# A change to a kernel

A Trainium2 kernel in Tile for eight cores. Each change is traced through the code before it is run; then its result is given, and at the end why.

## The inputs

From the reference program:

~~~python
kernel_name = 'mk_vit_tower_d1_tok_img1024_r4_a5115e'
~~~

The reference program's inputs, by name, type and shape, before any split over the cores:

~~~text
x: bfloat16 [64, 3, 96, 96]
L0_tok_W: bfloat16 [256, 768]
L0_tok_b: bfloat16 [256]
L0_attn_wq: bfloat16 [256, 256]
L0_attn_bq: bfloat16 [256]
L0_attn_wk: bfloat16 [256, 256]
L0_attn_bk: bfloat16 [256]
L0_attn_wv: bfloat16 [256, 256]
L0_attn_bv: bfloat16 [256]
L0_attn_wo: bfloat16 [256, 256]
L0_attn_bo: bfloat16 [256]
L0_attn_gamma: bfloat16 [256]
L0_attn_beta: bfloat16 [256]
L0_ffn_gate_w: bfloat16 [256, 8]
L0_ffn_w1: bfloat16 [8, 256, 1024]
L0_ffn_w2: bfloat16 [8, 1024, 256]
~~~

## The kernel

This version passes the check below.

~~~python
import numpy as np
import ml_dtypes
import concourse.bass as bass
import concourse.tile as tile
from concourse import mybir
from concourse.libnrt import ArmIdentity
from concourse.replica_groups import get_dma_mask_from_physical
ACT = mybir.ActivationFunctionType
ALU = mybir.AluOpType
AX = mybir.AxisListType
BF = mybir.dt.bfloat16
F16 = mybir.dt.float16
F32 = mybir.dt.float32
def input_shard_spec():
    return {"x": (("core_a", "core_b", "hbm"), None, None, None)}
def _consts():
    eye = np.eye(128, dtype=np.float32)
    nsel = np.zeros((128, 128), np.float32)
    kmask = np.zeros((128, 1), np.float32)
    pmask = np.zeros((128, 2), np.float32)
    for p in range(128):
        pmask[p, 1 - (p // 16) % 2] = -1e30
    dmask = np.zeros((128, 288), np.float32)
    for b in range(2):
        nsel[64 * b:64 * b + 36, 64 * b:64 * b + 64] = -1.0
        kmask[64 * b + 36:64 * b + 64] = -1e30
        dmask[64 * b:64 * b + 36] = np.repeat(np.eye(36), 8, axis=1)
    esel = np.zeros((128, 64), np.float32)
    for p in range(4):
        for d in range(16):
            esel[32 * p + 16 + d, 16 * p + d] = 1.0
    iota = np.broadcast_to(np.arange(1, 19, dtype=np.float32), (72, 18))
    dm = np.zeros((72, 2, 72), np.float32)
    for t in range(72):
        dm[t, t // 36, t] = 1.0
    om = np.zeros((1, 2, 72), np.float32)
    om[0, 0, 36:] = -1.0
    om[0, 1, :36] = -1.0
    off = np.zeros((64, 1), np.float32)
    off[32:] = 9.0
    rsum = np.zeros((64, 32), np.float32)
    for i in range(2):
        rsum[32 * i:32 * i + 32] = np.eye(32)
    return eye, nsel, kmask, pmask, dmask, esel, iota, dm.reshape(72, 144), om.reshape(1, 144), off, rsum
def kernel(tc, ins, outs):
    nc = tc.nc
    out = outs[0]
    x = ins["x"]
    eye, nsel_n, kmask_n, pmask_n, dmask_n, esel_n, iota_n, dm_n, om_n, off_n, rsum_n = _consts()
    bfn, hn = ml_dtypes.bfloat16, np.float16
    V, A, G, T = nc.vector, nc.scalar, nc.gpsimd, nc.tensor
    with (
        tc.tile_pool(name="sb", bufs=1) as sb,
        tc.tile_pool(name="wk", bufs=4) as wk,
    ):
        pool = []
        def newpool(name):
            if pool:
                endpool()
            cm = tc.tile_pool(name=name, bufs=1, space=bass.MemoryType.PSUM)
            pool.append(cm)
            pool.append(cm.__enter__())
            pool.reverse()
        def endpool():
            pool.pop().__exit__(None, None, None)
            pool.pop()
        def pO(shape, dt=F32, name="po"):
            return pool[0].tile(shape, dt, name=name, tag="O", bufs=7)
        def pP(shape, dt=F32, name="pp"):
            return pool[0].tile(shape, dt, name=name, tag="P", bufs=4)
        def pA(shape, dt=F32, name="pa"):
            return pool[0].tile(shape, dt, name=name, tag="A", bufs=3)
        def pB(shape, dt=F32, name="pb"):
            return pool[0].tile(shape, dt, name=name, tag="B", bufs=2)
        def const(arr, dt, name):
            t = sb.tile(list(arr.shape), dt, name=name)
            d = nc.inline_tensor(np.ascontiguousarray(arr), name="c_" + name)
            return t, d
        newpool("ps1")
        def load(arr, dt, name, eng):
            t, d = const(arr, dt, name)
            eng.dma_start(out=t[:], in_=d[:])
            return t
        A.add_instruction(mybir.InstLoadActFuncSet(name=nc.get_next_instruction_name(), act_func_set_id=6, ins=[], outs=[]))
        xp = sb.tile([96, 3, 768], BF, name="xp")
        Wsb = sb.tile([128, 2, 768], BF, name="Wsb")
        Wv = ins["L0_tok_W"].rearrange("(k p) f -> p k f", p=128)
        xv = [x[:, c].rearrange("b (g y) w -> b g (y w)", y=8) for c in range(3)]
        nc.sync.dma_start(out=xp[:, 0], in_=xv[0])
        nc.scalar.dma_start(out=xp[:, 1], in_=xv[1])
        idb = load(eye.astype(bfn), BF, "idb", nc.sync)
        nc.scalar.dma_start(out=xp[:, 2], in_=xv[2])
        nc.sync.dma_start(out=Wsb[:, :, 0:384], in_=Wv[:, :, 0:384])
        nc.scalar.dma_start(out=Wsb[:, :, 384:768], in_=Wv[:, :, 384:768])
        btok = sb.tile([1, 256], BF, name="btok")
        nc.sync.dma_start(out=btok[:], in_=ins["L0_tok_b"][:].unsqueeze(0))
        brow = sb.tile([36, 4, 32], BF, name="brow")
        V.memset(brow[:], 0.0)
        for s, o16, nm in ((0, 0, "bq"), (1, 0, "bk"), (1, 16, "bv")):
            nc.sync.dma_start(out=brow[32 * s:32 * s + 4, :, o16:o16 + 16], in_=ins["L0_attn_" + nm].rearrange("(g j d) -> g j d", g=4, j=4))
        wqr = sb.tile([128, 2, 256], BF, name="wqr")
        wkr = sb.tile([128, 2, 256], BF, name="wkr")
        wvr = sb.tile([128, 2, 256], BF, name="wvr")
        nc.sync.dma_start(out=wkr[:], in_=ins["L0_attn_wk"].rearrange("(k p) n -> p k n", p=128))
        nc.sync.dma_start(out=wvr[:], in_=ins["L0_attn_wv"].rearrange("(k p) n -> p k n", p=128))
        nc.sync.dma_start(out=wqr[:], in_=ins["L0_attn_wq"].rearrange("(k p) n -> p k n", p=128))
        rep = {}
        for nm in ("bo", "gamma", "beta"):
            rep[nm] = sb.tile([72, 256], BF, name="rep_" + nm)
            nc.sync.dma_start(out=rep[nm][:], in_=ins["L0_attn_" + nm][:].partition_broadcast(72))
        esel = load(esel_n.astype(hn), F16, "esel", nc.sync)
        nsel = load(nsel_n.astype(bfn), BF, "nsel", nc.sync)
        pmask = load(pmask_n, F32, "pmask", nc.sync)
        kmask = load(kmask_n, F32, "kmask", nc.sync)
        dmask = load(dmask_n.astype(bfn), BF, "dmask", nc.sync)
        wor = sb.tile([128, 8, 256], BF, name="wor")
        for p in range(4):
            nc.sync.dma_start(out=wor[32 * p:32 * p + 32], in_=ins["L0_attn_wo"].rearrange("(j r) n -> r j n", r=32))
        gw = sb.tile([128, 2, 8], BF, name="gw")
        nc.sync.dma_start(out=gw[:], in_=ins["L0_ffn_gate_w"].rearrange("(k p) n -> p k n", p=128))
        dm = load(dm_n, F32, "dm", nc.sync)
        om = load(om_n, F32, "om", nc.sync)
        iota = load(iota_n.astype(np.float32), F32, "iota", nc.sync)
        off = load(off_n, F32, "off", nc.sync)
        rsum = load(rsum_n.astype(hn), F16, "rsum", nc.sync)
        w1 = sb.tile([128, 8, 2, 1024], BF, name="w1")
        w2 = sb.tile([128, 8, 8, 256], BF, name="w2")
        for e in range(8):
            nc.sync.dma_start(out=w1[:, e], in_=ins["L0_ffn_w1"][e].rearrange("(k p) h -> p k h", p=128))
        for e in range(8):
            nc.sync.dma_start(out=w2[:, e], in_=ins["L0_ffn_w2"][e].rearrange("(k p) c -> p k c", p=128))
        wm = sb.tile([128, 512], BF, name="wm")
        V.memset(wm[:], 0.0)
        wz = [sb.tile([128, 128], BF, name=f"wz{i}") for i in range(2)]
        for i in range(2):
            G.memset(wz[i][:], 0.0)
        ones = sb.tile([1, 72], BF, name="ones")
        V.memset(ones[:], 1.0)
        onef = sb.tile([1, 32], F32, name="onef")
        V.memset(onef[:], 1.0)
        eps = sb.tile([72, 1], F32, name="eps")
        V.memset(eps[:], 1e-5)
        QC = sb.tile([128, 1184], F16, name="QC")
        KC = sb.tile([128, 1184], F16, name="KC")
        V.memset(QC[:, 1152:1184], 0.0)
        V.memset(KC[:, 1152:1184], 0.0)
        V2 = sb.tile([128, 16, 4, 2, 16], F16, name="V2")
        ones2 = sb.tile([128, 32], F16, name="ones2")
        V.memset(ones2[:], 1.0)
        mx = [sb.tile([128, 4, 8], BF, name=f"mx{i}") for i in range(2)]
        R = [sb.tile([128, 4, 36, 8], BF, name=f"R{i}") for i in range(2)]
        m9 = sb.tile([64, 16], F32, name="m9")
        G.memset(m9[:], -5.0)
        idh = sb.tile([128, 128], F16, name="idh")
        G.tensor_copy(out=idh[:], in_=idb[:])
        wq = sb.tile([128, 2, 16, 32], BF, name="wq")
        G.memset(wq[:, :, :, 16:32], 0.0)
        wkv = sb.tile([128, 2, 16, 32], BF, name="wkv")
        for k in range(2):
            G.tensor_copy(out=wkv[:, k, :, 0:16], in_=wkr[:, k].rearrange("p (j d) -> p j d", d=16))
            G.tensor_copy(out=wkv[:, k, :, 16:32], in_=wvr[:, k].rearrange("p (j d) -> p j d", d=16))
            G.tensor_copy(out=wq[:, k, :, 0:16], in_=wqr[:, k].rearrange("p (j d) -> p j d", d=16))
        Sel = sb.tile([72, 4, 8, 32], F16, name="Sel")
        SelA = sb.tile([72, 3, 8, 64], F16, name="SelA")
        SelB = sb.tile([72, 8, 32], F16, name="SelB")
        hT = [sb.tile([128, 8 * 72 + 16], BF, name=f"hT{e}") for e in range(8)]
        wps = pool[0].tile([128, 512], F32, name="wps", tag="W", bufs=1)
        def warm(n, t=wps, w=512, l=wm):
            for _ in range(n):
                T.matmul(t[:, 0:w], lhsT=l[:, 0:128], rhs=wm[:, 0:w], start=True, stop=True)
        warm(4)
        xT = sb.tile([128, 6, 288], BF, name="xT")
        xr = sb.tile([96, 3, 6, 128], BF, name="xr")
        WT = sb.tile([128, 6, 256], BF, name="WT")
        def xtr(c):
            V.tensor_copy(out=xr[:, c].rearrange("q g (y w) -> q y g w", w=16), in_=xp[:, c].rearrange("q (y g w) -> q y g w", g=6, w=16))
            t = pO([128, 6, 96], BF, name="xtp")
            for g in range(6):
                T.transpose(out=t[:, g, :], in_=xr[:, c, g, :], identity=idb[0:96, 0:96])
            (V.tensor_copy if c == 2 else A.copy)(xT[:, c * 2:c * 2 + 2, :].rearrange("p y (b g) -> p g b y", g=6), t[:].rearrange("p g (b y) -> p g b y", y=2))
        def wtr(half):
            t = pO([128, 3, 256], BF, name="wtp")
            for f in range(3):
                for k in range(2):
                    T.transpose(out=t[:, f, k * 128:(k + 1) * 128],
                                in_=Wsb[:, k, (half * 3 + f) * 128:(half * 3 + f + 1) * 128], identity=idb[:])
            (V.tensor_copy if half == 0 else A.copy)(WT[:, half * 3:half * 3 + 3, :], t[:])
        xtr(0)
        xtr(1)
        xtr(2)
        wtr(0)
        wtr(1)
        xn = sb.tile([72, 4, 256], F16, name="xn")
        xnb = sb.tile([72, 4, 256], F16, name="xnb")
        hs = sb.tile([72, 4, 256], F32, name="hs")
        hb = sb.tile([72, 4, 256], F32, name="hb")
        def stats(src, name):
            st = wk.tile([72, 6], F32, name="st", tag="st")
            V.bn_stats(out=st[:], in_=src)
            mv = wk.tile([72, 2], F32, name="mv", tag="mv")
            V.bn_aggr(out=mv[:], in_=st[:])
            lv = wk.tile([72, 1], F32, name="lv", tag="lv")
            A.activation(lv[:], mv[:, 1:2], ACT.Ln, bias=eps[:])
            rs = wk.tile([72, 1], F32, name="rs", tag="rs")
            A.activation(rs[:], lv[:], ACT.Exp, scale=-0.5)
            return mv, rs
        xnT = sb.tile([128, 2, 288], F16, name="xnT")
        hps = []
        def embed(p):
            hp = pO([72, 256], name="hp")
            o = hp[:]
            T.matmul(o, lhsT=ones[:], rhs=btok[:], start=True, stop=False)
            for f in range(6):
                T.matmul(o, lhsT=xT[:, f, p * 72:p * 72 + 72], rhs=WT[:, f, :], start=False, stop=(f == 5))
            mv, rs = stats(o, "1")
            V.tensor_scalar(out=xn[:, p], in0=o, scalar1=mv[:, 0:1], scalar2=rs[:], op0=ALU.subtract, op1=ALU.mult)
            A.copy(hs[:, p], o)
            G.tensor_tensor(out=xnb[:, p], in0=xn[:, p], in1=rep["bo"][:], op=ALU.add)
            G.tensor_tensor(out=hb[:, p], in0=hs[:, p], in1=rep["beta"][:], op=ALU.add)
        xtt = {}
        def xntr(p):
            if p % 2 == 0:
                xtt[0] = pO([128, 2, 2, 72], F16, name="xntp")
            t = xtt[0][:, p % 2]
            for k in range(2):
                T.transpose(out=t[:, k], in_=xn[:, p, k * 128:(k + 1) * 128], identity=idh[0:72, 0:72])
            (V.tensor_copy if p < 2 else A.copy)(xnT[:, :, p * 72:p * 72 + 72], t)
        embed(0)
        embed(1)
        embed(2)
        embed(3)
        G.memset(Sel[:], 0.0)
        G.memset(SelA[:], 0.0)
        G.memset(SelB[:], 0.0)
        for e in range(8):
            G.memset(hT[e][:, 576:592], 0.0)
        bcol = sb.tile([128, 2, 4], F32, name="bcol")
        bt = pO([128, 36], BF, name="bt")
        T.transpose(out=bt[:], in_=brow[:].rearrange("g j r -> g (j r)"), identity=idb[0:36, 0:36])
        V.tensor_copy(out=bcol[:, 0], in_=bt[:, 0:4])
        V.tensor_copy(out=bcol[:, 1], in_=bt[:, 32:36])
        for p in range(4):
            xntr(p)
            warm(2 if p < 3 else 0)
        QK1 = [sb.tile([128, 4, 288], F16, name=f"QK1_{s}") for s in range(2)]
        for g in range(4):
            for s, w in ((0, wq), (1, wkv)):
                t = pO([128, 288], name="qk1")
                for k in range(2):
                    T.matmul(t[:], lhsT=w[:, k, 4 * g:4 * g + 4, :].rearrange("f j r -> f (j r)"), rhs=xnT[:, k, :],
                             start=(k == 0), stop=(k == 1))
                if s == 0:
                    V.tensor_scalar(out=QK1[s][:, g, :], in0=t[:], scalar1=bcol[:, s, g:g + 1], scalar2=None, op0=ALU.add)
                else:
                    A.activation(QK1[s][:, g, :], t[:], ACT.Identity, bias=bcol[:, s, g:g + 1])
        for jj in range(4):
            for s, dst in ((0, QC), (1, KC)):
                t = pO([128, 4, 72], name="qk2")
                for p in range(4):
                    T.matmul(t[32 * p:32 * p + 32], lhsT=idh[:, 32 * jj:32 * jj + 32], rhs=QK1[s][:, :, p * 72:p * 72 + 72],
                             start=True, stop=True)
                (V.tensor_copy if s == 0 else A.copy)(
                    dst[:, 0:1152].rearrange("r (t g j) -> r j g t", g=4, j=4)[:, jj], t[:])
        newpool("ps2")
        ctxT = sb.tile([128, 576], F16, name="ctxT")
        PTs = [sb.tile([128, 2, 8, 36], F16, name=f"PT{i}") for i in range(4)]
        tS, tT = {}, {}
        def spots(i):
            for hh in range(8):
                for ab in range(2):
                    for p in range(4):
                        yield hh, ab, p, i * 576 + (hh * 2 + ab) * 36
        def two(name):
            return [pP([128, 2, 512], name=name) for _ in range(2)]
        def doS(i):
            S = tS[i] = two("S")
            for hh, ab, p, c0 in spots(i):
                T.matmul(S[p // 2][64 * ab:64 * ab + 64, p % 2, hh * 36:hh * 36 + 36],
                         lhsT=QC[32 * p:32 * p + 16, c0:c0 + 64], rhs=KC[32 * p:32 * p + 16, c0:c0 + 36], start=True, stop=True)
        def doMax(i):
            S = tS[i]
            for g in range(2):
                V.tensor_reduce(out=mx[i][:, 2 * g:2 * g + 2, :], in_=S[g][:, :, 0:288].rearrange("q p (h k) -> q p h k", k=36),
                                op=ALU.max, axis=AX.X)
        def doR(i):
            for g in range(2):
                V.tensor_tensor(out=R[i][:, 2 * g:2 * g + 2], in0=mx[i][:, 2 * g:2 * g + 2, :].unsqueeze(2).to_broadcast([128, 2, 36, 8]),
                                in1=dmask[:].rearrange("p (q h) -> p q h", h=8).unsqueeze(1).to_broadcast([128, 2, 36, 8]), op=ALU.mult)
        def doST(i):
            ST = tT[i] = tT[i] if i in tT else two("ST")
            for hh, ab, p, c0 in spots(i):
                T.matmul(ST[p // 2][64 * ab:64 * ab + 64, p % 2, hh * 36:hh * 36 + 36],
                         lhsT=KC[32 * p:32 * p + 16, c0:c0 + 64], rhs=QC[32 * p:32 * p + 16, c0:c0 + 36],
                         start=(hh == 0), stop=False, skip_group_check=True)
        def doN(i):
            ST = tT[i]
            for p in range(4):
                T.matmul(ST[p // 2][:, p % 2, 0:288], lhsT=nsel[:], rhs=R[i][:, p].rearrange("q k h -> q h k"),
                         start=False, stop=True, skip_group_check=True)
            for g in range(2):
                A.activation(PTs[2 * i + g][:].rearrange("k p h q -> k p (h q)"), ST[g][:, :, 0:288], ACT.Exp, scale=0.25, bias=kmask[:])
        def doAV(i):
            N, D = two("C")
            for ab in range(2):
                for p in range(4):
                    T.matmul(D[32 * p:32 * p + 32, ab, 0:288], lhsT=ones2[64 * ab:64 * ab + 36, :],
                             rhs=PTs[2 * i + p // 2][64 * ab:64 * ab + 36, p % 2].rearrange("k h q -> k (h q)"), start=True, stop=True)
            for hh in range(8):
                for ab in range(2):
                    for p in range(4):
                        T.matmul(N[32 * p:32 * p + 32, ab, hh * 36:hh * 36 + 36],
                                 lhsT=V2[64 * ab:64 * ab + 36, i * 8 + hh, p].rearrange("k b d -> k (b d)"),
                                 rhs=PTs[2 * i + p // 2][64 * ab:64 * ab + 36, p % 2, hh, :], start=True, stop=True)
            rc = wk.tile([128, 2, 288], F32, name="rc", tag="rc", bufs=2)
            A.activation(rc[:], D[:, :, 0:288], ACT.Ln)
            tp = []
            for par in range(2):
                rp = wk.tile([128, 2, 144], F32, name="rp", tag="rp", bufs=4)
                A.activation(rp[:], rc[:, :, par:288:2], ACT.Exp, scale=-1.0, bias=pmask[:, par:par + 1])
                t = wk.tile([128, 2, 144], F16, name="tp", tag="tp", bufs=4)
                V.tensor_tensor(out=t[:], in0=N[:, :, par:288:2], in1=rp[:], op=ALU.mult)
                tp.append(t)
            V.tensor_tensor(out=ctxT[:, i * 288:i * 288 + 288].rearrange("r (h b c) -> r b h c", h=8, b=2),
                            in0=tp[0][:].rearrange("r b (h c) -> r b h c", h=8), in1=tp[1][:].rearrange("r b (h c) -> r b h c", h=8), op=ALU.add)
        def doV(banks, n0):
            for n, (bk, cnt) in enumerate(banks):
                for m in range(cnt):
                    h8 = n0 + 3 * n + m
                    for ab in range(2):
                        c0 = (h8 * 2 + ab) * 36
                        T.matmul(bk[64 * ab:64 * ab + 64, m * 64:m * 64 + 64], lhsT=KC[:, c0:c0 + 64], rhs=esel[:], start=True, stop=True)
                h0 = n0 + 3 * n
                A.copy(V2[:, h0:h0 + cnt], bk[:, 0:64 * cnt].rearrange("k (h p d) -> k h p d", h=cnt, p=4)
                       .unsqueeze(3).to_broadcast([128, cnt, 4, 2, 16]))
        def spare(tiles):
            return [t[:, b, 288:480] for t in tiles for b in range(2)]
        doS(0)
        doMax(0)
        tT[0] = two("ST")
        doV([(b, 3) for b in spare(tT[0])], 0)
        doST(0)
        doR(0)
        doS(1)
        doN(0)
        doMax(1)
        doR(1)
        sp1 = spare(tS[1])
        doV([(sp1[0], 3), (sp1[1], 1)], 12)
        doST(1)
        doN(1)
        doAV(0)
        doAV(1)
        opt = [pP([72, 2, 512], name="ops") for _ in range(2)]
        ops = [opt[p // 2][:, p % 2, 0:256] for p in range(4)]
        for p in range(4):
            T.matmul(ops[p], lhsT=idh[0:72, 0:72], rhs=xnb[:, p], start=True, stop=False, skip_group_check=True)
        h2 = sb.tile([72, 4, 256], F32, name="h2")
        x2 = sb.tile([72, 4, 256], F16, name="x2")
        x2T = sb.tile([128, 2, 288], F16, name="x2T")
        ctv = ctxT[:].rearrange("r (t j) -> r j t", j=8)
        for j in range(8):
            for p in range(4):
                T.matmul(ops[p], lhsT=ctv[32 * p:32 * p + 32, j, :], rhs=wor[32 * p:32 * p + 32, j, :],
                         start=False, stop=(j == 7), skip_group_check=True)
        def col(nm):
            return sb.tile([72, 4], F32, name=nm)
        def bstats(src, mv):
            st = wk.tile([72, 6], F32, name="st", tag="st")
            V.bn_stats(out=st[:], in_=src)
            V.bn_aggr(out=mv, in_=st[:])
        def rsq(mv, rs, lv, p0, n):
            A.activation(lv[:, p0:p0 + n], mv[:, p0:p0 + n, 1], ACT.Ln, bias=eps[:])
            A.activation(rs[:, p0:p0 + n], lv[:, p0:p0 + n], ACT.Exp, scale=-0.5)
        mvA = sb.tile([72, 4, 2], F32, name="mvA")
        mvB = sb.tile([72, 4, 2], F32, name="mvB")
        lvA, rsA, lvB, rsB, nmA, nmB = (col(n) for n in ("lvA", "rsA", "lvB", "rsB", "nmA", "nmB"))
        t1 = sb.tile([72, 4, 256], F32, name="t1")
        def nmr(nm, mv, rs, p):
            V.scalar_tensor_tensor(out=nm[:, p:p + 1], in0=mv[:, p, 0:1], scalar=-1.0, in1=rs[:, p:p + 1], op0=ALU.mult, op1=ALU.mult)
        def lnT(p):
            V.scalar_tensor_tensor(out=t1[:, p], in0=ops[p], scalar=mvA[:, p, 0:1], in1=rep["gamma"][:], op0=ALU.subtract, op1=ALU.mult)
        def lnH(p):
            V.scalar_tensor_tensor(out=h2[:, p], in0=t1[:, p], scalar=rsA[:, p:p + 1], in1=hb[:, p], op0=ALU.mult, op1=ALU.add)
            bstats(h2[:, p], mvB[:, p])
        ngm = col("ngm")
        gs = col("gs")
        ge = sb.tile([72, 4, 8], F32, name="ge")
        def lnX(p, act):
            if act:
                nmr(nmB, mvB, rsB, p)
                A.activation(x2[:, p], h2[:, p], ACT.Identity, scale=rsB[:, p:p + 1], bias=nmB[:, p:p + 1])
            else:
                V.tensor_scalar(out=x2[:, p], in0=h2[:, p], scalar1=mvB[:, p, 0:1], scalar2=rsB[:, p:p + 1], op0=ALU.subtract, op1=ALU.mult)
        def lnG(p):
            xpt = pP([128, 2, 72], F16, name="x2tp")
            sct = pP([72, 8], F32, name="sc")
            for k in range(2):
                T.transpose(out=xpt[:, k], in_=x2[:, p, k * 128:(k + 1) * 128], identity=idh[0:72, 0:72])
            V.tensor_copy(out=x2T[:, :, p * 72:p * 72 + 72], in_=xpt[:])
            for k in range(2):
                T.matmul(sct[:], lhsT=x2T[:, k, p * 72:p * 72 + 72], rhs=gw[:, k, :], start=(k == 0), stop=(k == 1))
            V.tensor_reduce(out=ngm[:, p:p + 1], in_=sct[:], op=ALU.max, axis=AX.X, negate=True)
            A.activation(ge[:, p], sct[:], ACT.Exp, bias=ngm[:, p:p + 1], accum_out=gs[:, p:p + 1])
        for p in range(4):
            bstats(ops[p], mvA[:, p])
        rsq(mvA, rsA, lvA, 0, 4)
        for p in (2, 3, 1):
            lnT(p)
        nmr(nmA, mvA, rsA, 0)
        A.activation(t1[:, 0], ops[0], ACT.Identity, scale=rsA[:, 0:1], bias=nmA[:, 0:1])
        G.tensor_tensor(out=t1[:, 0], in0=t1[:, 0], in1=rep["gamma"][:], op=ALU.mult)
        G.tensor_tensor(out=h2[:, 0], in0=t1[:, 0], in1=hb[:, 0], op=ALU.add)
        lnH(2)
        lnH(3)
        rsq(mvB, rsB, lvB, 2, 2)
        lnH(1)
        lnX(2, False)
        lnX(3, False)
        bstats(h2[:, 0], mvB[:, 0])
        rsq(mvB, rsB, lvB, 0, 2)
        lnG(2)
        lnG(3)
        lnX(1, False)
        lnX(0, True)
        lnG(1)
        lnG(0)
        h2a = sb.tile([108, 2, 256], F32, name="h2a")
        nc.sync.dma_start(out=h2a[36:108, 1], in_=h2[:, 2])
        nc.sync.dma_start(out=h2a[0:72, 0], in_=h2[:, 0])
        nc.sync.dma_start(out=h2a[72:108, 0], in_=h2[0:36, 1])
        nc.sync.dma_start(out=h2a[0:36, 1], in_=h2[36:72, 1])
        newpool("ps3")
        ptt = pA([128, 2, 512], name="pt")
        pt = ptt[0:64, 0, 0:72]
        for i in range(2):
            T.matmul(pt[32 * i:32 * i + 32], lhsT=onef[:], rhs=om[:, i * 72:i * 72 + 72], start=True, stop=False, skip_group_check=True)
        wt = pA([128, 2, 512], name="wt")
        dmy = sb.tile([72, 1], F32, name="dmy")
        A.activation(dmy[:], ge[:, 0, 0:1], ACT.Gelu)
        V.reciprocal(out=gs[:], in_=gs[:])
        pr = sb.tile([72, 4, 8], F32, name="pr")
        V.tensor_tensor(out=pr[:], in0=ge[:], in1=gs[:].unsqueeze(2).to_broadcast([72, 4, 8]), op=ALU.mult)
        for i in range(2):
            T.matmul(pt[32 * i:32 * i + 32], lhsT=pr[:].rearrange("t p e -> t (p e)"), rhs=dm[:, i * 72:i * 72 + 72],
                     start=False, stop=True, skip_group_check=True)
        G.tensor_copy(out=wz[0][0:72, 0:32], in_=pr[:].rearrange("t p e -> t (p e)"))
        warm(10, wt[:, 0], 256, wz[0])
        m8 = sb.tile([64, 8], F32, name="m8")
        V.max(out=m8[:], in_=pt)
        wr = sb.tile([64, 72], F32, name="wr")
        V.match_replace(out=wr[:], in_to_replace=m8[:], in_values=pt, imm_value=-2.0)
        V.max(out=m9[:, 8:16], in_=wr[:])
        wr2 = sb.tile([64, 72], F32, name="wr2")
        V.match_replace(out=wr2[:], in_to_replace=m9[:, 1:9], in_values=wr[:], imm_value=-2.0)
        selm = sb.tile([64, 72], F32, name="selm")
        V.tensor_scalar(out=selm[:], in0=wr2[:], scalar1=-1.5, scalar2=None, op0=ALU.is_lt)
        cum = sb.tile([64, 72], F32, name="cum")
        V.tensor_tensor_scan(out=cum[:], data0=selm[:], data1=selm[:], initial=off[:], op0=ALU.add, op1=ALU.max)
        code = sb.tile([64, 72], F16, name="code")
        V.tensor_tensor(out=code[:], in0=cum[:], in1=selm[:], op=ALU.mult)
        G.tensor_copy(out=wz[1][0:64, 0:8], in_=code[:, 0:8])
        cd = pB([72, 4, 8], name="cd")
        T.matmul(cd[:].rearrange("t p e -> t (p e)"), lhsT=code[:], rhs=rsum[:], start=True, stop=True)
        warm(2, wt[:, 1], 256, wz[1])
        xin = [[sb.tile([128, 4, 72], F16, name=f"xin{q}{ch}") for ch in range(2)] for q in range(2)]
        for q in range(2):
            for hf in range(2):
                V.tensor_tensor(out=Sel[:, hf * 2:hf * 2 + 2, q * 4:q * 4 + 4, 0:18],
                                in0=cd[:, hf * 2:hf * 2 + 2, q * 4:q * 4 + 4].unsqueeze(3).to_broadcast([72, 2, 4, 18]),
                                in1=iota[:].unsqueeze(1).unsqueeze(1).to_broadcast([72, 2, 4, 18]), op=ALU.is_equal)
            ts = [pA([128, 2, 512], name="xinp")[:, 0], pB([128, 512], name="xinp")]
            for ch in range(2):
                for p in range(4):
                    T.matmul(ts[ch][:, p * 72:p * 72 + 72], lhsT=x2[:, p, ch * 128:(ch + 1) * 128],
                             rhs=Sel[:, p, q * 4:q * 4 + 4, 0:18], start=True, stop=True)
            for ch in range(2):
                (V.tensor_copy if ch == 1 else A.copy)(
                    xin[q][ch][:].rearrange("c e (p s) -> c p e s", s=18),
                    ts[ch][:, 0:288].rearrange("c (p e s) -> c p e s", p=4, s=18))
            for p in range(4):
                dst = SelA[:, p, q * 4:q * 4 + 4, 18 * p:18 * p + 18] if p < 3 else SelB[:, q * 4:q * 4 + 4, 0:18]
                G.tensor_tensor(out=dst, in0=Sel[:, p, q * 4:q * 4 + 4, 0:18],
                                in1=pr[:, p, q * 4:q * 4 + 4].unsqueeze(2).to_broadcast([72, 4, 18]), op=ALU.mult)
        ysA = [sb.tile([128, 256], BF, name=f"ysA{m}") for m in range(4)]
        ysB = [sb.tile([128, 128], BF, name=f"ysB{i}") for i in range(4)]
        mineA = [sb.tile([108, 256], BF, name=f"mineA{g}") for g in range(2)]
        mineB = sb.tile([72, 256], BF, name="mineB")
        everyA = sb.tile([108, 7, 2, 256], BF, name="everyA")
        everyB = sb.tile([72, 7, 256], BF, name="everyB")
        def ffn1(e):
            t = pA([128, 2, 512], name="l1")
            for k8 in range(8):
                for k in range(2):
                    T.matmul(t[:, k8 // 4, (k8 % 4) * 72:(k8 % 4) * 72 + 72], lhsT=w1[:, e, k, k8 * 128:(k8 + 1) * 128],
                             rhs=xin[e // 4][k][:, e % 4, :], start=(k == 0), stop=(k == 1))
            A.activation(hT[e][:, 0:576].rearrange("p (b c) -> p b c", b=2), t[:, :, 0:288], ACT.Gelu)
        def ffn2A(m):
            y = pB([128, 256], name="y")
            for k8 in range(8):
                for e2 in range(2):
                    e = 2 * m + e2
                    T.matmul(y[64 * e2:64 * e2 + 64, :], lhsT=hT[e][:, k8 * 72:k8 * 72 + 64],
                             rhs=w2[:, e, k8, :], start=(k8 == 0), stop=(k8 == 7), skip_group_check=True)
            V.tensor_copy(out=ysA[m][:], in_=y[:])
        yB = []
        def ffn2B(q, ks):
            if ks[0] == 0:
                yB.append(pB([128, 256], name="y"))
            y = yB[q]
            for k8 in ks:
                for e4 in range(4):
                    e = q * 4 + e4
                    T.matmul(y[32 * e4:32 * e4 + 32, :], lhsT=hT[e][:, k8 * 72 + 54:k8 * 72 + 86],
                             rhs=w2[:, e, k8, :], start=(k8 == 0), stop=(k8 == 7), skip_group_check=True)
            if ks[-1] == 7:
                for i in range(2):
                    V.tensor_copy(out=ysB[2 * q + i][:], in_=y[:, 128 * i:128 * i + 128])
        SWT = sb.tile([128, 14, 72], F16, name="SWT")
        def swt():
            swp = pB([128, 14, 72], F16, name="swp")
            for m in range(4):
                for p in range(3):
                    T.transpose(out=swp[:, 3 * m + p, :], in_=SelA[:, p, 2 * m:2 * m + 2, :].rearrange("t e s -> t (e s)"), identity=idh[0:72, 0:72])
            for q in range(2):
                T.transpose(out=swp[:, 12 + q, :], in_=SelB[:, q * 4:q * 4 + 4, :].rearrange("t e s -> t (e s)"), identity=idh[0:72, 0:72])
            V.tensor_copy(out=SWT[:], in_=swp[:])
        fo = []
        def combA(ms):
            for m in ms:
                for g in range(2):
                    if m == 0:
                        fo.append(pA([108, 2, 512], name="fo")[:, 0, 0:256])
                    T.matmul(fo[g], lhsT=SWT[:, 3 * m:3 * m + 3, :].rearrange("s p t -> s (p t)")[:, 108 * g:108 * g + 108], rhs=ysA[m][:],
                             start=(m == 0), stop=(m == 3), skip_group_check=True)
            if ms[-1] == 3:
                for g in range(2):
                    V.tensor_tensor(out=mineA[g][:], in0=fo[g], in1=h2a[:, g], op=ALU.add)
        def combB(q):
            for i in range(2):
                T.matmul(foB[:, i, 0:128], lhsT=SWT[:, 12 + q, :], rhs=ysB[2 * q + i][:], start=(q == 0), stop=(q == 1), skip_group_check=True)
        for e in range(4):
            ffn1(e)
        ffn2A(0)
        ffn1(4)
        ffn1(5)
        ffn2A(1)
        ffn1(6)
        ffn1(7)
        swt()
        ffn2A(2)
        combA([0, 1])
        ffn2A(3)
        combA([2])
        ffn2B(0, range(4))
        combA([3])
        ffn2B(0, range(4, 8))
        ffn2B(1, range(8))
        foB = pA([72, 2, 512], name="foB")
        combB(0)
        combB(1)
        V.tensor_tensor(out=mineB[:].rearrange("t (i c) -> t i c", i=2), in0=foB[:, :, 0:128], in1=h2[:, 3].rearrange("t (i c) -> t i c", i=2), op=ALU.add)
        endpool()
        ov = out.rearrange("(r b) t c -> r (b t) c", r=8)
        parts = [(everyA[:, :, g], mineA[g][:], ov[:, 108 * g:108 * g + 108, :].rearrange("r q c -> q r c")) for g in range(2)]
        parts.append((everyB[:], mineB[:], ov[:, 216:288, :].rearrange("r q c -> q r c")))
        peers = {int(a.logical): a.pa for a in (ArmIdentity(k, n=128) for k in range(128))}
        with tc.collective(replica_groups=[list(range(8))], shared_outs=[everyA[:], everyB[:]], sems=3) as cc:
            for arm in tc.SwitchCoreId([mybir.EngineType.Pool, mybir.EngineType.SP], n=128):
                rank = arm.logical % 8
                if rank == 0:
                    cc.wait_entry_barrier(synchronizes=[everyA[:], everyB[:]])
                    inc = sum(bin(get_dma_mask_from_physical(peers[arm.logical + r].phys, arm.pa.phys)).count("1") for r in range(1, 8))
                    for sem, (ev, mn, o) in zip(cc.sems, parts):
                        cc.wait_inc(sem, inc, acquire=[ev])
                        nc.sync.dma_start(out=o[:, 0], in_=mn)
                        nc.sync.dma_start(out=o[:, 1:8], in_=ev)
                else:
                    to = peers[arm.logical - rank]
                    for sem, (ev, mn, o) in zip(cc.sems, parts):
                        cc.remote_dma(ev[:, rank - 1], mn, remote_sem=sem, pid=to.pnc, routing_id=to.rid,
                                      dma_engine_mask=get_dma_mask_from_physical(arm.pa.phys, to.phys))
~~~

## The check

Each version is built for the chip and then run in the instruction-level simulator with its race detector on. The run must end, and the outputs must be finite and agree with the reference within bounds. A version can fail by a data race, a semaphore race, a deadlock, NaN or inf, wrong values, a read of memory that it has not written, or a refusal by the build. The simulator fills memory that was never written with NaN and refuses most reads of bytes that still belong to an earlier tile. Tile gives a tile its slot at its first write; tiles of one tag take their slots in the order in which the code first writes them, while other ready work may be reordered; a deadlock over slots is found when the kernel is built.

## Change 1, to the kernel above

~~~diff
--- before.py
+++ after.py
@@ -98,6 +98,10 @@
         V.memset(brow[:], 0.0)
         for s, o16, nm in ((0, 0, "bq"), (1, 0, "bk"), (1, 16, "bv")):
             nc.sync.dma_start(out=brow[32 * s:32 * s + 4, :, o16:o16 + 16], in_=ins["L0_attn_" + nm].rearrange("(g j d) -> g j d", g=4, j=4))
+        won = sb.tile([128, 2, 256], BF, name="won")
+        nc.sync.dma_start(out=won[:], in_=ins["L0_attn_wo"].rearrange("(k p) n -> p k n", p=128))
+        gw = sb.tile([128, 2, 8], BF, name="gw")
+        nc.sync.dma_start(out=gw[:], in_=ins["L0_ffn_gate_w"].rearrange("(k p) n -> p k n", p=128))
         wqr = sb.tile([128, 2, 256], BF, name="wqr")
         wkr = sb.tile([128, 2, 256], BF, name="wkr")
         wvr = sb.tile([128, 2, 256], BF, name="wvr")
@@ -105,19 +109,14 @@
         nc.sync.dma_start(out=wvr[:], in_=ins["L0_attn_wv"].rearrange("(k p) n -> p k n", p=128))
         nc.sync.dma_start(out=wqr[:], in_=ins["L0_attn_wq"].rearrange("(k p) n -> p k n", p=128))
         rep = {}
-        for nm in ("bo", "gamma", "beta"):
-            rep[nm] = sb.tile([72, 256], BF, name="rep_" + nm)
-            nc.sync.dma_start(out=rep[nm][:], in_=ins["L0_attn_" + nm][:].partition_broadcast(72))
+        for nm, n, src in (("bo", 72, "L0_attn_bo"), ("gamma", 128, "L0_attn_gamma"), ("beta", 72, "L0_attn_beta"), ("btok", 72, "L0_tok_b")):
+            rep[nm] = sb.tile([n, 256], BF, name="rep_" + nm)
+            nc.sync.dma_start(out=rep[nm][:], in_=ins[src][:].partition_broadcast(n))
         esel = load(esel_n.astype(hn), F16, "esel", nc.sync)
         nsel = load(nsel_n.astype(bfn), BF, "nsel", nc.sync)
         pmask = load(pmask_n, F32, "pmask", nc.sync)
         kmask = load(kmask_n, F32, "kmask", nc.sync)
         dmask = load(dmask_n.astype(bfn), BF, "dmask", nc.sync)
-        wor = sb.tile([128, 8, 256], BF, name="wor")
-        for p in range(4):
-            nc.sync.dma_start(out=wor[32 * p:32 * p + 32], in_=ins["L0_attn_wo"].rearrange("(j r) n -> r j n", r=32))
-        gw = sb.tile([128, 2, 8], BF, name="gw")
-        nc.sync.dma_start(out=gw[:], in_=ins["L0_ffn_gate_w"].rearrange("(k p) n -> p k n", p=128))
         dm = load(dm_n, F32, "dm", nc.sync)
         om = load(om_n, F32, "om", nc.sync)
         iota = load(iota_n.astype(np.float32), F32, "iota", nc.sync)
@@ -125,14 +124,30 @@
         rsum = load(rsum_n.astype(hn), F16, "rsum", nc.sync)
         w1 = sb.tile([128, 8, 2, 1024], BF, name="w1")
         w2 = sb.tile([128, 8, 8, 256], BF, name="w2")
-        for e in range(8):
+        W2 = sb.tile([128, 2, 521], F16, name="W2")
+        wor = sb.tile([128, 8, 521], F16, name="wor")
+        wdr = tc.tile_pool(name="dr", bufs=1, space=bass.MemoryType.DRAM)
+        wdram = wdr.__enter__().tile([256, 521], F16, name="wdram")
+        def load1(e):
             nc.sync.dma_start(out=w1[:, e], in_=ins["L0_ffn_w1"][e].rearrange("(k p) h -> p k h", p=128))
-        for e in range(8):
-            nc.sync.dma_start(out=w2[:, e], in_=ins["L0_ffn_w2"][e].rearrange("(k p) c -> p k c", p=128))
+        load1(0)
+        load1(1)
+        def load2():
+            nc.sync.dma_start(out=wdram[:].rearrange("(k p) n -> p k n", p=128), in_=W2[:])
+            for p in range(4):
+                nc.sync.dma_start(out=wor[32 * p:32 * p + 32], in_=wdram[:].rearrange("(j r) n -> r j n", r=32))
+            for e in range(2, 8):
+                load1(e)
+            for e in range(8):
+                nc.sync.dma_start(out=w2[:, e], in_=ins["L0_ffn_w2"][e].rearrange("(k p) c -> p k c", p=128))
         wm = sb.tile([128, 512], BF, name="wm")
         V.memset(wm[:], 0.0)
-        wz = [sb.tile([128, 128], BF, name=f"wz{i}") for i in range(2)]
-        for i in range(2):
+        o256 = sb.tile([128, 128], BF, name="o256")
+        G.memset(o256[:], 1.0 / 256)
+        gwx = sb.tile([128, 2, 9], F16, name="gwx")
+        G.memset(gwx[:], 1.0 / 256)
+        wz = [sb.tile([128, 128], BF, name=f"wz{i}") for i in range(3)]
+        for i in range(3):
             G.memset(wz[i][:], 0.0)
         ones = sb.tile([1, 72], BF, name="ones")
         V.memset(ones[:], 1.0)
@@ -169,6 +184,60 @@
             for _ in range(n):
                 T.matmul(t[:, 0:w], lhsT=l[:, 0:128], rhs=wm[:, 0:w], start=True, stop=True)
         warm(4)
+        jk = [sb.tile([128, 256], BF, name=f"jk{i}") for i in range(2)]
+        wmean = sb.tile([128, 2], F32, name="wmean")
+        bmean = sb.tile([72, 1], F32, name="bmean")
+        boc = sb.tile([72, 256], F16, name="boc")
+        bb = sb.tile([72, 256], F16, name="bb")
+        def wprep():
+            for k in range(2):
+                A.activation(jk[0][:], won[:, k], ACT.Identity, scale=1.0 / 256, accum_out=wmean[:, k:k + 1])
+            A.activation(jk[0][0:72], rep["bo"][:], ACT.Identity, scale=1.0 / 256, accum_out=bmean[:])
+            G.tensor_tensor(out=boc[:], in0=rep["bo"][:], in1=bmean[:].to_broadcast([72, 256]), op=ALU.subtract)
+            G.tensor_tensor(out=W2[:, :, 0:256], in0=won[:], in1=wmean[:].unsqueeze(2).to_broadcast([128, 2, 256]), op=ALU.subtract)
+            G.tensor_tensor(out=W2[:, :, 256:512], in0=W2[:, :, 0:256], in1=rep["gamma"][:].unsqueeze(1).to_broadcast([128, 2, 256]), op=ALU.mult)
+            G.tensor_tensor(out=bb[:], in0=rep["beta"][:], in1=rep["btok"][:], op=ALU.add)
+        gxg = sb.tile([128, 2, 9], F16, name="gxg")
+        S1 = sb.tile([72, 4, 9], F32, name="S1")
+        cT = sb.tile([128, 2, 2, 72], F16, name="cT")
+        def gprep():
+            gm = pO([128, 8], name="gm")
+            for k in range(2):
+                T.matmul(gm[:], lhsT=o256[:], rhs=gw[:, k, :], start=(k == 0), stop=(k == 1))
+            V.tensor_tensor(out=gwx[:, :, 0:8], in0=gw[:], in1=gm[:].unsqueeze(1).to_broadcast([128, 2, 8]), op=ALU.subtract)
+            wg = pO([128, 6, 9], name="wgp")
+            for f in range(6):
+                for k in range(2):
+                    T.matmul(wg[:, f, :], lhsT=Wsb[:, k, f * 128:(f + 1) * 128], rhs=gwx[:, k, :], start=(k == 0), stop=(k == 1))
+            wgs = sb.tile([128, 6, 9], F16, name="wgs")
+            V.tensor_copy(out=wgs[:], in_=wg[:])
+            gt = pO([128, 2, 72], BF, name="gtp")
+            for k in range(2):
+                T.transpose(out=gt[:, k], in_=rep["gamma"][0:72, k * 128:(k + 1) * 128], identity=idb[0:72, 0:72])
+            V.tensor_tensor(out=gxg[:], in0=gwx[:], in1=gt[:, :, 0:1].to_broadcast([128, 2, 9]), op=ALU.mult)
+            ct = pO([128, 2, 2, 72], F16, name="ctp")
+            for i, v in enumerate((boc, bb)):
+                for k in range(2):
+                    T.transpose(out=ct[:, i, k], in_=v[:, k * 128:(k + 1) * 128], identity=idh[0:72, 0:72])
+            A.copy(cT[:], ct[:])
+            s1 = pO([72, 4, 9], name="s1p")
+            for p in range(4):
+                for k in range(2):
+                    T.matmul(s1[:, p, :], lhsT=cT[:, 1, k, :], rhs=gwx[:, k, :], start=(k == 0), stop=False)
+                for f in range(6):
+                    T.matmul(s1[:, p, :], lhsT=xT[:, f, p * 72:p * 72 + 72], rhs=wgs[:, f, :], start=False, stop=(f == 5))
+            V.tensor_copy(out=S1[:], in_=s1[:])
+            wt_ = pO([128, 2, 256], F16, name="wotp")
+            for k in range(2):
+                for n in range(2):
+                    T.transpose(out=wt_[:, n, k * 128:(k + 1) * 128], in_=W2[:, k, 256 + n * 128:256 + (n + 1) * 128], identity=idh[:])
+            wts = sb.tile([128, 2, 256], F16, name="wts")
+            A.copy(wts[:], wt_[:])
+            wog = pO([128, 2, 9], name="wogp")
+            for k in range(2):
+                for n in range(2):
+                    T.matmul(wog[:, k, :], lhsT=wts[:, n, k * 128:(k + 1) * 128], rhs=gwx[:, n, :], start=(n == 0), stop=(n == 1))
+            V.tensor_copy(out=W2[:, :, 512:521], in_=wog[:])
         xT = sb.tile([128, 6, 288], BF, name="xT")
         xr = sb.tile([96, 3, 6, 128], BF, name="xr")
         WT = sb.tile([128, 6, 256], BF, name="WT")
@@ -185,6 +254,7 @@
                     T.transpose(out=t[:, f, k * 128:(k + 1) * 128],
                                 in_=Wsb[:, k, (half * 3 + f) * 128:(half * 3 + f + 1) * 128], identity=idb[:])
             (V.tensor_copy if half == 0 else A.copy)(WT[:, half * 3:half * 3 + 3, :], t[:])
+        wprep()
         xtr(0)
         xtr(1)
         xtr(2)
@@ -215,7 +285,7 @@
             mv, rs = stats(o, "1")
             V.tensor_scalar(out=xn[:, p], in0=o, scalar1=mv[:, 0:1], scalar2=rs[:], op0=ALU.subtract, op1=ALU.mult)
             A.copy(hs[:, p], o)
-            G.tensor_tensor(out=xnb[:, p], in0=xn[:, p], in1=rep["bo"][:], op=ALU.add)
+            G.tensor_tensor(out=xnb[:, p], in0=xn[:, p], in1=boc[:], op=ALU.add)
             G.tensor_tensor(out=hb[:, p], in0=hs[:, p], in1=rep["beta"][:], op=ALU.add)
         xtt = {}
         def xntr(p):
@@ -229,6 +299,9 @@
         embed(1)
         embed(2)
         embed(3)
+        xng = sb.tile([72, 4, 256], F16, name="xng")
+        for p in range(4):
+            G.tensor_tensor(out=xng[:, p], in0=xnb[:, p], in1=rep["gamma"][0:72], op=ALU.mult)
         G.memset(Sel[:], 0.0)
         G.memset(SelA[:], 0.0)
         G.memset(SelB[:], 0.0)
@@ -242,6 +315,8 @@
         for p in range(4):
             xntr(p)
             warm(2 if p < 3 else 0)
+        gprep()
+        load2()
         QK1 = [sb.tile([128, 4, 288], F16, name=f"QK1_{s}") for s in range(2)]
         for g in range(4):
             for s, w in ((0, wq), (1, wkv)):
@@ -350,99 +425,93 @@
         doN(1)
         doAV(0)
         doAV(1)
-        opt = [pP([72, 2, 512], name="ops") for _ in range(2)]
-        ops = [opt[p // 2][:, p % 2, 0:256] for p in range(4)]
+        opt = [pP([128, 2, 512], name="ops") for _ in range(2)]
+        ops = [opt[p // 2][0:72, p % 2, 0:256] for p in range(4)]
+        G.tensor_copy(out=wz[2][:, 0:8], in_=PTs[3][:, 0, 0, 0:8])
+        warm(9, opt[0][:, 0], 256, wz[2])
         for p in range(4):
             T.matmul(ops[p], lhsT=idh[0:72, 0:72], rhs=xnb[:, p], start=True, stop=False, skip_group_check=True)
         h2 = sb.tile([72, 4, 256], F32, name="h2")
         x2 = sb.tile([72, 4, 256], F16, name="x2")
-        x2T = sb.tile([128, 2, 288], F16, name="x2T")
         ctv = ctxT[:].rearrange("r (t j) -> r j t", j=8)
         for j in range(8):
             for p in range(4):
-                T.matmul(ops[p], lhsT=ctv[32 * p:32 * p + 32, j, :], rhs=wor[32 * p:32 * p + 32, j, :],
+                T.matmul(ops[p], lhsT=ctv[32 * p:32 * p + 32, j, :], rhs=wor[32 * p:32 * p + 32, j, 0:256],
                          start=False, stop=(j == 7), skip_group_check=True)
-        def col(nm):
-            return sb.tile([72, 4], F32, name=nm)
-        def bstats(src, mv):
+        ogt = [pP([72, 2, 512], name="ogs") for _ in range(2)]
+        ogs = [ogt[p // 2][:, p % 2] for p in range(4)]
+        for p in range(4):
+            for k in range(2):
+                T.matmul(ogs[p][:, 256:265], lhsT=xnT[:, k, p * 72:p * 72 + 72], rhs=gxg[:, k, :], start=(k == 0), stop=False, skip_group_check=True)
+            for k in range(2):
+                T.matmul(ogs[p][:, 256:265], lhsT=cT[:, 0, k, :], rhs=gxg[:, k, :], start=False, stop=False, skip_group_check=True)
+            T.matmul(ogs[p][:, 0:256], lhsT=idh[0:72, 0:72], rhs=xng[:, p], start=False, stop=False, skip_group_check=True)
+        for j in range(8):
+            for p in range(4):
+                T.matmul(ogs[p][:, 0:265], lhsT=ctv[32 * p:32 * p + 32, j, :], rhs=wor[32 * p:32 * p + 32, j, 256:521],
+                         start=False, stop=(j == 7), skip_group_check=True)
+        mv = sb.tile([72, 2, 2], F32, name="mvA")
+        va = sb.tile([72, 2], F32, name="va")
+        lA = [sb.tile([72, 2], F32, name=f"lA{g}") for g in range(2)]
+        rA = [sb.tile([72, 2], F32, name=f"rA{g}") for g in range(2)]
+        for p in (0, 1):
             st = wk.tile([72, 6], F32, name="st", tag="st")
-            V.bn_stats(out=st[:], in_=src)
-            V.bn_aggr(out=mv, in_=st[:])
-        def rsq(mv, rs, lv, p0, n):
-            A.activation(lv[:, p0:p0 + n], mv[:, p0:p0 + n, 1], ACT.Ln, bias=eps[:])
-            A.activation(rs[:, p0:p0 + n], lv[:, p0:p0 + n], ACT.Exp, scale=-0.5)
-        mvA = sb.tile([72, 4, 2], F32, name="mvA")
-        mvB = sb.tile([72, 4, 2], F32, name="mvB")
-        lvA, rsA, lvB, rsB, nmA, nmB = (col(n) for n in ("lvA", "rsA", "lvB", "rsB", "nmA", "nmB"))
-        t1 = sb.tile([72, 4, 256], F32, name="t1")
-        def nmr(nm, mv, rs, p):
-            V.scalar_tensor_tensor(out=nm[:, p:p + 1], in0=mv[:, p, 0:1], scalar=-1.0, in1=rs[:, p:p + 1], op0=ALU.mult, op1=ALU.mult)
-        def lnT(p):
-            V.scalar_tensor_tensor(out=t1[:, p], in0=ops[p], scalar=mvA[:, p, 0:1], in1=rep["gamma"][:], op0=ALU.subtract, op1=ALU.mult)
-        def lnH(p):
-            V.scalar_tensor_tensor(out=h2[:, p], in0=t1[:, p], scalar=rsA[:, p:p + 1], in1=hb[:, p], op0=ALU.mult, op1=ALU.add)
-            bstats(h2[:, p], mvB[:, p])
-        ngm = col("ngm")
-        gs = col("gs")
+            V.bn_stats(out=st[:], in_=ops[p])
+            V.bn_aggr(out=mv[:, p], in_=st[:])
+        for p in (2, 3):
+            A.activation(jk[0][0:72], ops[p], ACT.Square, scale=1.0 / 16, accum_out=va[:, p - 2:p - 1])
+        for g, src in ((0, mv[:, :, 1]), (1, va[:])):
+            A.activation(lA[g][:], src, ACT.Ln, bias=eps[:])
+            A.activation(rA[g][:], lA[g][:], ACT.Exp, scale=-0.5)
+        sx = sb.tile([72, 4, 9], F32, name="sx")
+        nm = [sb.tile([72, 1], F32, name=f"nm{p}") for p in range(4)]
+        vb = sb.tile([72, 4], F32, name="vb")
+        for p in range(4):
+            rs = rA[p // 2][:, p % 2:p % 2 + 1]
+            V.scalar_tensor_tensor(out=sx[:, p], in0=ogs[p][:, 256:265], scalar=rs, in1=S1[:, p], op0=ALU.mult, op1=ALU.add)
+            V.tensor_scalar(out=nm[p][:], in0=sx[:, p, 8:9], scalar1=-1.0, scalar2=None, op0=ALU.mult)
+            V.scalar_tensor_tensor(out=h2[:, p], in0=ogs[p][:, 0:256], scalar=rs, in1=hb[:, p], op0=ALU.mult, op1=ALU.add)
+            A.activation(jk[1][0:72], h2[:, p], ACT.Square, bias=nm[p][:], accum_out=vb[:, p:p + 1])
+        smx = sb.tile([72, 4], F32, name="smx")
+        V.tensor_reduce(out=smx[:], in_=sx[:, :, 0:8], op=ALU.max, axis=AX.X)
+        lx = sb.tile([72, 4, 8], F32, name="lx")
+        V.tensor_tensor(out=lx[:], in0=sx[:, :, 0:8], in1=smx[:].unsqueeze(2).to_broadcast([72, 4, 8]), op=ALU.subtract)
+        lB = sb.tile([72, 4], F32, name="lB")
+        rB = sb.tile([72, 4], F32, name="rB")
+        A.activation(lB[:], vb[:], ACT.Ln, scale=1.0 / 256, bias=eps[:])
+        A.activation(rB[:], lB[:], ACT.Exp, scale=-0.5)
+        lz = sb.tile([72, 4, 8], F32, name="lz")
+        V.tensor_tensor(out=lz[:], in0=lx[:], in1=rB[:].unsqueeze(2).to_broadcast([72, 4, 8]), op=ALU.mult)
         ge = sb.tile([72, 4, 8], F32, name="ge")
-        def lnX(p, act):
-            if act:
-                nmr(nmB, mvB, rsB, p)
-                A.activation(x2[:, p], h2[:, p], ACT.Identity, scale=rsB[:, p:p + 1], bias=nmB[:, p:p + 1])
-            else:
-                V.tensor_scalar(out=x2[:, p], in0=h2[:, p], scalar1=mvB[:, p, 0:1], scalar2=rsB[:, p:p + 1], op0=ALU.subtract, op1=ALU.mult)
-        def lnG(p):
-            xpt = pP([128, 2, 72], F16, name="x2tp")
-            sct = pP([72, 8], F32, name="sc")
-            for k in range(2):
-                T.transpose(out=xpt[:, k], in_=x2[:, p, k * 128:(k + 1) * 128], identity=idh[0:72, 0:72])
-            V.tensor_copy(out=x2T[:, :, p * 72:p * 72 + 72], in_=xpt[:])
-            for k in range(2):
-                T.matmul(sct[:], lhsT=x2T[:, k, p * 72:p * 72 + 72], rhs=gw[:, k, :], start=(k == 0), stop=(k == 1))
-            V.tensor_reduce(out=ngm[:, p:p + 1], in_=sct[:], op=ALU.max, axis=AX.X, negate=True)
-            A.activation(ge[:, p], sct[:], ACT.Exp, bias=ngm[:, p:p + 1], accum_out=gs[:, p:p + 1])
+        A.activation(ge[:], lz[:], ACT.Exp)
+        gs = sb.tile([72, 4], F32, name="gs")
+        V.tensor_reduce(out=gs[:], in_=ge[:], op=ALU.add, axis=AX.X)
+        nb = sb.tile([72, 4], F32, name="nb")
         for p in range(4):
-            bstats(ops[p], mvA[:, p])
-        rsq(mvA, rsA, lvA, 0, 4)
-        for p in (2, 3, 1):
-            lnT(p)
-        nmr(nmA, mvA, rsA, 0)
-        A.activation(t1[:, 0], ops[0], ACT.Identity, scale=rsA[:, 0:1], bias=nmA[:, 0:1])
-        G.tensor_tensor(out=t1[:, 0], in0=t1[:, 0], in1=rep["gamma"][:], op=ALU.mult)
-        G.tensor_tensor(out=h2[:, 0], in0=t1[:, 0], in1=hb[:, 0], op=ALU.add)
-        lnH(2)
-        lnH(3)
-        rsq(mvB, rsB, lvB, 2, 2)
-        lnH(1)
-        lnX(2, False)
-        lnX(3, False)
-        bstats(h2[:, 0], mvB[:, 0])
-        rsq(mvB, rsB, lvB, 0, 2)
-        lnG(2)
-        lnG(3)
-        lnX(1, False)
-        lnX(0, True)
-        lnG(1)
-        lnG(0)
+            G.tensor_tensor(out=nb[:, p:p + 1], in0=nm[p][:], in1=rB[:, p:p + 1], op=ALU.mult)
         h2a = sb.tile([108, 2, 256], F32, name="h2a")
-        nc.sync.dma_start(out=h2a[36:108, 1], in_=h2[:, 2])
         nc.sync.dma_start(out=h2a[0:72, 0], in_=h2[:, 0])
         nc.sync.dma_start(out=h2a[72:108, 0], in_=h2[0:36, 1])
         nc.sync.dma_start(out=h2a[0:36, 1], in_=h2[36:72, 1])
+        nc.sync.dma_start(out=h2a[36:108, 1], in_=h2[:, 2])
         newpool("ps3")
         ptt = pA([128, 2, 512], name="pt")
         pt = ptt[0:64, 0, 0:72]
         for i in range(2):
             T.matmul(pt[32 * i:32 * i + 32], lhsT=onef[:], rhs=om[:, i * 72:i * 72 + 72], start=True, stop=False, skip_group_check=True)
         wt = pA([128, 2, 512], name="wt")
+        x2t = [x2[:, p] for p in range(4)]
+        for p in range(3):
+            A.activation(x2t[p], h2[:, p], ACT.Identity, scale=rB[:, p:p + 1], bias=nb[:, p:p + 1])
         dmy = sb.tile([72, 1], F32, name="dmy")
-        A.activation(dmy[:], ge[:, 0, 0:1], ACT.Gelu)
+        A.activation(dmy[:], x2[:, 2, 0:1], ACT.Gelu)
         V.reciprocal(out=gs[:], in_=gs[:])
         pr = sb.tile([72, 4, 8], F32, name="pr")
         V.tensor_tensor(out=pr[:], in0=ge[:], in1=gs[:].unsqueeze(2).to_broadcast([72, 4, 8]), op=ALU.mult)
         for i in range(2):
             T.matmul(pt[32 * i:32 * i + 32], lhsT=pr[:].rearrange("t p e -> t (p e)"), rhs=dm[:, i * 72:i * 72 + 72],
                      start=False, stop=True, skip_group_check=True)
+        V.tensor_scalar(out=x2t[3], in0=h2[:, 3], scalar1=nm[3][:], scalar2=rB[:, 3:4], op0=ALU.add, op1=ALU.mult)
         G.tensor_copy(out=wz[0][0:72, 0:32], in_=pr[:].rearrange("t p e -> t (p e)"))
         warm(10, wt[:, 0], 256, wz[0])
         m8 = sb.tile([64, 8], F32, name="m8")
@@ -579,3 +648,4 @@
                     for sem, (ev, mn, o) in zip(cc.sems, parts):
                         cc.remote_dma(ev[:, rank - 1], mn, remote_sem=sem, pid=to.pnc, routing_id=to.rid,
                                       dma_engine_mask=get_dma_mask_from_physical(arm.pa.phys, to.phys))
+        wdr.__exit__(None, None, None)
~~~

### Trace

1. Hunks in order.
- Loads: new `won` [128,2,256] and an earlier `gw`; `rep["gamma"]` grows to 128 partitions, `rep["btok"]` is new; the BF `wor` goes.
- `W2` [128,2,521] F16, `wor` [128,8,521] F16 and DRAM tile `wdram` [256,521]; `load1` and `load2` split the weight DMAs.
- `o256`, `gwx`, a third `wz`.
- `wprep` and `gprep`: mean-removed weights and a folded gate, seven new tag-O tiles.
- `xnb` takes `boc`; `xng` is new; the calls `gprep()`, `load2()`.
- Tail: `opt` at 128 partitions, `warm(9, ...)`, two `ogt` tiles on tag P; new statistics, gate and `x2`; the transposes of `x2` go.
- `wdr.__exit__` at the end.

2. Algebra of the first normalisation. `wmean` is the row mean of `won` (scale 1/256 with `accum_out`), so `W2[:, :, 0:256]` has zero mean over outputs; `boc` also, and `xn` is already normalised. `ops[p]` is therefore centred. `va` sums (x/16)^2 over 256 columns, which is the variance; p=0,1 use `bn_stats`. `ogs[p][:,0:256]` gets `xng` = gamma*(xn+boc) plus ctx times `W2g`, so h2 = ogs*rs + hb agrees with the removed `lnT`/`lnH`.

3. Gate fold. `gm` is the feature mean of `gw` in every row (o256 = 1/256, k=0,1), so `gwx[:, :, 0:8]` is centred and column 8 stays 1/256 from the memset. Columns 256:265 of `ogs` gather xn@gxg, boc@gxg and ctx@wog, with `gxg` = gamma*gwx. `S1` = (beta+btok)@gwx + x@wgs, with `wgs` = Wsb^T@gwx: exactly hb@gwx. Column 8 of `sx` is mean(h2), so `nm` is its negative. `(sx-smx)*rB` equals the normalised logits minus their maximum, since rB is positive. Softmax follows. `x2` = (h2+nm)*rB, or h2*rB + nm*rB through `nb`. Values agree; F16 rounding of the folded weights is of the size that F16 `x2` had.

4. Index check of `wog`. `wt_[:, n, k*128...]` is the transpose of `W2[:, k, 256+n*128...]`; lhsT `wts[:, n, k*128:...]` contracts over n and gives rows of block k. Written to `W2[:, k, 512:521]`. `wdram` row is k*128+p; `wor` takes row j*32+r, as the old wo load did. The use `256:521` is 265 columns, matching `0:265`.

5. Who writes `W2` before the DMA? 0:256 and 256:512 by GpSimd in `wprep`, 512:521 by VectorE at the end of `gprep`; `load2()` comes after in the code, so all three are tracked. The four `wor` reads follow the `wdram` write; the Trainium skill says queue order alone gives no order between DMAs, but `wdram` is a Tile tile, so the read-after-write gets a semaphore. The DMA casts nothing: F16 to F16 throughout. The SP queue waits on `W2` with only later weight loads and `h2a` behind it; nothing before `W2` needs those. `w1` 0 and 1 go out earlier, 2 to 7 later, all indices covered.

6. Written-bits of `ogs`. For p=0: `start=True` on columns 256:265 clears the bits of the whole bank over quadrants 0 to 2 (72 rows). The next three add to those columns. The `xng` matmul on 0:256 has start=False and finds clear bits, so it overwrites; the PSUM page describes this. The j loop then adds on all 265 columns. The last p=3 is its own bank (`ogt[1][:,1]`). Each p has one bank, so row tiles 32p do not share one. In `ops`, `warm` writes `opt[0][:,0]` and `ops[0]` restarts with start=True. Closed.

7. Slots. Tag P is 4 slots of two banks: C of `doAV(0)`, C of `doAV(1)`, then `opt` takes the first pair, `ogt` the second. First writes come in that order on TensorE, and each release needs only the `tp`/`rc` work of an earlier tile. In `gprep` tag O has 7 slots: gm, wgp, gtp, ctp, s1p, wotp, wogp, each read by VectorE or ScalarE before any later tile is needed. `cT` feeds s1p after `ctp` is copied. No cycle.

8. Legality. `gxg` has one PSUM input (`gt`). Every GpSimd operand added is SBUF, among them won, wmean, bmean, W2, rep, boc, xnb, `PTs[3]`, nm, rB. F16 and BF mix in matmuls as operands only, neither is F32. `accum_out` targets are F32. F16 and BF transposes write PSUM in the input dtype. Rows of 521 F16 start at even bytes, which is element alignment. wgp is 216 B, wotp 1024 B, s1p 144 B per partition: one bank each. All 128 partitions of `PTs[3]` are written by the Exp, so `wz[2]` is finite and its product with zero `wm` is zero.

9. Does SBUF still fit? Bytes per partition.
- Loads and constants through `rsum`: 17144; w1, w2: 65536; W2, wor: 10420; sum 93100.
- wm through idh: 16312, sum 109412; wq, wkv: 4096; Sel, SelA, SelB: 5632; hT: 9472; sum 128612.
- jk, boc, bb, means: 2060; gxg, S1, cT, wgs, wts: 1888; xT, xr, WT: 11136; xn, xnb, hs, hb: 12288; xnT, xng: 3200; sum 159184.
- bcol, QK1: 4640; ctxT, PT: 5760; h2, x2: 6144; small tail tiles: 712; h2a: 2048; sum 178488.
- Router tiles: 1460; xin: 2304; ys: 3072; mine: 1536; every: 10752; SWT: 2016; sum 199628.
- wk: 160 + 4608 + 4608 + 2304 = 11680; sum 211308.

Rounding the odd tiles up to 32 bytes adds about 1090, hence about 212400, against 224-16 = about 208 KiB, about 212,800. It fits by about 400 bytes. The usable figure is given as approximate, so a small reservation elsewhere could turn this into a refusal.

10. Remaining places. `rep["gamma"][0:72]` is used where 72 rows are needed. `jk` is overwritten scratch, never read. `dmy` reads `x2[:,2]` after its write. `h2a` reads h2 after all writers. VectorE, ScalarE and TensorE touches of one `ogs` bank are serialised by Tile. `wdr` is a DRAM pool closed at the end after its last reader; PSUM pools come and go inside its life, but they are another space.

11. Weighing: no wrong index, unwritten byte or cycle was found. The riskiest new access is `ogs[p][:, 0:256]` with start=False, closed by the preceding `start=(k == 0)` on the same bank. The remaining risk is the narrow SBUF total, then rounding that might flip a selected token. The forecast is a pass.

Verdict before the run: it passes the check (chance of passing: 70 in 100).

### Result

The version passed the check.

## Why change 1 passed

A near version read memory that it had not written, or went out of bounds:

~~~text
concourse.bass_interp.WorkerFailure: Worker process crashed during simulation: 1 (exit code 1), 2 (exit code 1), 3 (exit code 1), 4 (exit code 1), 5 (exit code 1), 6 (exit code 1), 7 (exit code 1), 8 (exit code 1)
Worker 1 raised RuntimeError: Attempt to read data for psum tensor ops_1091 (id: 49) accessed memory that's potentially conflicting with
- C_922 (line 70, id: 46)
(The other workers' errors are in this exception's `raised`, and on stderr.)
~~~

From that version to this one:

~~~diff
--- before.py
+++ after.py
@@ -181,7 +181,7 @@
         hT = [sb.tile([128, 8 * 72 + 16], BF, name=f"hT{e}") for e in range(8)]
         wps = pool[0].tile([128, 512], F32, name="wps", tag="W", bufs=1)
-        def warm(n, t=wps, w=512, l=wm, start=True):
+        def warm(n, t=wps, w=512, l=wm):
             for _ in range(n):
-                T.matmul(t[:, 0:w], lhsT=l[:, 0:128], rhs=wm[:, 0:w], start=start, stop=True, skip_group_check=not start)
+                T.matmul(t[:, 0:w], lhsT=l[:, 0:128], rhs=wm[:, 0:w], start=True, stop=True)
         warm(4)
         jk = [sb.tile([128, 256], BF, name=f"jk{i}") for i in range(2)]
@@ -428,8 +428,8 @@
         opt = [pP([128, 2, 512], name="ops") for _ in range(2)]
         ops = [opt[p // 2][0:72, p % 2, 0:256] for p in range(4)]
+        G.tensor_copy(out=wz[2][:, 0:8], in_=PTs[3][:, 0, 0, 0:8])
+        warm(9, opt[0][:, 0], 256, wz[2])
         for p in range(4):
             T.matmul(ops[p], lhsT=idh[0:72, 0:72], rhs=xnb[:, p], start=True, stop=False, skip_group_check=True)
-        G.tensor_copy(out=wz[2][:, 0:8], in_=PTs[3][:, 0, 0, 0:8])
-        warm(9, opt[0][:, 0, 256:512], 256, wz[2], False)
         h2 = sb.tile([72, 4, 256], F32, name="h2")
         x2 = sb.tile([72, 4, 256], F16, name="x2")
~~~

The tightest place is the filler on the `ops` tile. The pair `opt` takes the slots of an earlier `C` pair, whose matmuls wrote columns 0:288 on all 128 partitions. In the passing version `warm(9, opt[0][:, 0], 256, wz[2])` stands before the `ops` matmuls and always uses `start=True`, so it overwrites 128 rows; `ops[0]` then restarts with `start=True`.

The near version ran the filler after the `xnb` matmuls, on `opt[0][:, 0, 256:512]`, with start False. That is an accumulation, hence a read wherever the written-bit is set. The preceding `ops[0]` start covers 72 rows, and the PSUM page has such a matmul clear its bank over whole quadrants, here partitions 0 to 95. Partitions 96 to 127 keep the bits of `C`, which overlap the filler at columns 256:288. The message gives exactly such a read, of `ops_1091` against `C_922`; it names neither partitions nor instruction, so these are likely.

The new `ogs` matmuls also add with start False, but only on the 72 rows whose bank `start=(k == 0)` on 256:265 has just cleared, and those passed.

On a chip. No chip run of this version is shown, and a pass in the simulator leaves that open.

The trace in hindsight. The forecast was right. Step 6 decided it: it checks the bits of `ogs` and notes that "`ops[0]` restarts with start=True" after `warm`.

Step 5 is false in "only later weight loads and `h2a` behind it": the output stores, such as `nc.sync.dma_start(out=o[:, 0], in_=mn)`, are on that queue too.

Step 9 is false in "small tail tiles: 712": `mv` through `nb` come to 696. The later sums fall by 16, to 211292 before rounding; the margin stays about 400 bytes.

Step 10 is false in naming ScalarE among the engines that touch an `ogs` bank: only TensorE writes `ogs` and only VectorE reads it, while the ScalarE squares read `ops` and `h2`.

The build settles step 9's doubt about space, and the run settles the doubt in step 11 about a flipped token, for this input.

To carry over. When a filler matmul is put into a reused PSUM slot, compare its rows and columns with what an earlier `start=True` in that bank cleared: a matmul without it reads whatever bits remain, including quadrants that a 72-row start never touches.
